# A change to a kernel

A Trainium2 kernel in Tile for eight cores. Each change is traced through the code before it is run; then its result is given, and at the end why.

## The inputs

From the reference program:

~~~python
kernel_name = 'mk_recurrent_d1_jaxref_r2_8f5a67'
_drawn_inputs = setup_float32
def setup_float32(seed: int=0):
    np.random.seed(seed)
    _w = jnp.asarray
    def _L0_attn_setup():
        import jax, jax.numpy as jnp
        import numpy as np
        from jax import lax
        B, S, H = (8, 2048, 512)
        key = jax.random.key(0)
        ks = jax.random.split(key, 9)
        x = jax.random.normal(ks[0], (B, S, H), dtype=jnp.float32)
        time_decay = jax.random.normal(ks[1], (H,), dtype=jnp.float32) * 0.01
        time_mix_k = jnp.ones((H,), dtype=jnp.float32) * 0.5
        time_mix_v = jnp.ones((H,), dtype=jnp.float32) * 0.5
        time_mix_r = jnp.ones((H,), dtype=jnp.float32) * 0.5
        sc = 1.0 / np.sqrt(H)
        Wk = jax.random.uniform(ks[2], (H, H), jnp.float32, -sc, sc)
        Wv = jax.random.uniform(ks[3], (H, H), jnp.float32, -sc, sc)
        Wr = jax.random.uniform(ks[4], (H, H), jnp.float32, -sc, sc)
        Wo = jax.random.uniform(ks[5], (H, H), jnp.float32, -sc, sc)
        return {'x': x, 'time_decay': time_decay, 'time_mix_k': time_mix_k, 'time_mix_v': time_mix_v, 'time_mix_r': time_mix_r, 'Wk': Wk, 'Wv': Wv, 'Wr': Wr, 'Wo': Wo}
    _L0_attn_in = _L0_attn_setup()
    def _L0_ffn_setup():
        import jax, jax.numpy as jnp
        import numpy as np
        INT8_MAX = 127.0
        def _absmax_scale(x, axes):
            amax = jnp.max(jnp.abs(x), axis=axes, keepdims=True)
            return jnp.maximum(amax, 1e-12) / INT8_MAX
        key = jax.random.key(0)
        k1, k2 = jax.random.split(key)
        lhs = jax.random.normal(k1, (4, 4096, 512), dtype=jnp.float32)
        rhs = jax.random.normal(k2, (512, 512), dtype=jnp.float32)
        return {'lhs': lhs, 'rhs': rhs}
    _L0_ffn_in = _L0_ffn_setup()
    _d = {'L0_attn_x': _L0_attn_in['x'], 'L0_attn_time_decay': _L0_attn_in['time_decay'], 'L0_attn_time_mix_k': _L0_attn_in['time_mix_k'], 'L0_attn_time_mix_v': _L0_attn_in['time_mix_v'], 'L0_attn_time_mix_r': _L0_attn_in['time_mix_r'], 'L0_attn_Wk': _L0_attn_in['Wk'], 'L0_attn_Wv': _L0_attn_in['Wv'], 'L0_attn_Wr': _L0_attn_in['Wr'], 'L0_attn_Wo': _L0_attn_in['Wo'], 'L0_ffn_rhs': _L0_ffn_in['rhs']}
    _x0 = _d['L0_attn_x']
    _d['L0_attn_x'] = jax.random.normal(jax.random.fold_in(jax.random.key(0), 1), (8, 2048, 512), dtype=_x0.dtype)
    del _x0
    return _d
def setup_float32(seed=0):
    import zlib
    import numpy as np
    out = dict(_drawn_inputs(seed))
    spreads = {'L0_attn_time_mix_k': (0.5, 0.2),
     'L0_attn_time_mix_v': (0.5, 0.2),
     'L0_attn_time_mix_r': (0.5, 0.2)}
    factors = {'L0_attn_time_decay': 8.0}
    for name, (base, spread) in spreads.items():
        noise = np.random.default_rng([zlib.crc32(name.encode()), seed]).standard_normal(out[name].shape)
        drawn = base * np.exp(spread * noise) if base else spread * noise
        out[name] = jnp.asarray(drawn.astype(out[name].dtype))
    for name, factor in factors.items():
        out[name] = (out[name] * factor).astype(out[name].dtype)
    return out
def setup_inputs():
    return {k: jnp.asarray(v).astype(jnp.bfloat16) for k, v in setup_float32(0).items()}
~~~

## The kernel

This version passes the check below.

~~~python
from concourse import mybir
import concourse.bass as bass
from concourse.masks import make_identity
from concourse.libnrt import PhysicalAddress
from concourse.replica_groups import get_dma_mask_from_physical, logical_to_physical_core_id
A = mybir.AluOpType
AF = mybir.ActivationFunctionType
AX = mybir.AxisListType
BF, F16, F32 = mybir.dt.bfloat16, mybir.dt.float16, mybir.dt.float32
ET = mybir.EngineType
POOL, SP = ET.Pool, ET.SP
MAGIC = 1536.0
EPS = 2.0 ** -20
GROUPS = [(0, 1)] + [(t, 2) for t in range(1, 15, 2)] + [(15, 1)]
NGR = len(GROUPS)
def input_shard_spec():
    return {"L0_attn_x": (("core_a", "core_b", "hbm"), None, None)}
def kernel(tc, ins, outs):
    with tc.manual_schedule(engines={ET.PE, ET.DVE, ET.Activation, ET.Pool, ET.SP}):
        body(tc, ins, outs)
def body(tc, ins, outs):
    nc = tc.nc
    V, S, G, T = nc.vector, nc.scalar, nc.gpsimd, nc.tensor
    out = outs[0]
    x_d = ins["L0_attn_x"]
    with tc.sbuf_pool(name="const", bufs=1) as cp, tc.sbuf_pool(name="xp", bufs=1) as xp, \
            tc.sbuf_pool(name="wk", bufs=2) as wk, \
            tc.psum_pool(name="pt", bufs=2) as pt, tc.psum_pool(name="pm", bufs=3) as pm:
        wp_cm = tc.sbuf_pool(name="prep", bufs=1)
        wp = wp_cm.__enter__()
        vec = cp.tile([12, 128], BF, name="vec")
        xs = xp.tile([128, 16, 512], BF, name="xs")
        def load_vec(eng, i, nm):
            eng.dma_start(out=vec[4 * i:4 * i + 4, :], in_=ins[nm][:].rearrange("(b p) -> b p", p=128))
        def load_x(a, b):
            nc.sync.dma_start(out=xs[:, a:b, :], in_=x_d[0, a * 128:b * 128, :].rearrange("(t p) c -> p t c", p=128))
        wn = {}
        def load_w(k, nm):
            w = wp.tile([128, 4, 512], BF, name=f"w{k}")
            nc.sync.dma_start(out=w[:], in_=ins[nm][:, :].rearrange("(b p) c -> p b c", p=128))
            wn[k] = w
        load_x(0, 1)
        load_vec(S, 0, "L0_attn_time_decay")
        load_vec(nc.sync, 1, "L0_attn_time_mix_v")
        load_vec(S, 2, "L0_attn_time_mix_r")
        load_w("r", "L0_attn_Wr")
        load_x(1, 3)
        load_w("o", "L0_attn_Wo")
        load_w("q", "L0_ffn_rhs")
        load_w("v", "L0_attn_Wv")
        load_x(3, 5)
        load_x(5, 9)
        load_x(9, 16)
        idh = cp.tile([128, 128], F16, name="idh")
        make_identity(nc, idh[:])
        idb = cp.tile([128, 128], BF, name="idb")
        V.tensor_copy(idb[:], idh[:])
        magic = cp.tile([128, 1], F32, name="magic")
        V.memset(magic[:], MAGIC)
        mhalf = cp.tile([128, 2], F32, name="mhalf")
        V.memset(mhalf[:], -0.5)
        zero = wp.tile([128, 512], BF, name="zero")
        V.memset(zero[:], 0.0)
        junk = cp.tile([128, 1], F32, name="junk")
        def warm(n):
            ps = pm.tile([128, 2, 512], F32, name="mm")
            for _ in range(n):
                T.matmul(ps[:, 0, :], lhsT=zero[:, :128], rhs=zero[:], start=True, stop=True)
        dec = cp.tile([128, 4], F32, name="dec")
        e1 = cp.tile([128, 4], F32, name="e1")
        tm = cp.tile([128, 8], F32, name="tm")
        sm = cp.tile([128, 8], F32, name="sm")
        ta = cp.tile([128, 8], F32, name="ta")
        ti = cp.tile([128, 8], F32, name="ti")
        rho = cp.tile([128, 8], F32, name="rho")
        tah = cp.tile([128, 4], F32, name="tah")
        def cols():
            pv = pt.tile([128, 12], BF, name="pv", tag="tp", bufs=1)
            T.transpose(pv[:], vec[:], idb[:12, :12])
            S.activation(e1[:], pv[:, 0:4], AF.Exp)
            S.activation(dec[:], e1[:], AF.Exp, scale=-1.0)
            S.activation(junk[:], magic[:], AF.Silu)
            V.tensor_copy(tm[:], pv[:, 4:12])
            G.tensor_tensor(sm[:], tm[:], tm[:], op=A.mult)
            G.tensor_scalar(sm[:], sm[:], EPS * EPS, 2.0 * EPS, op0=A.is_lt, op1=A.mult)
            G.tensor_tensor(ta[:], tm[:], sm[:], op=A.add)
            G.tensor_scalar(rho[:], tm[:], -1.0, 1.0, op0=A.mult, op1=A.add)
            V.reciprocal(ti[:], ta[:])
            G.tensor_tensor(rho[:], rho[:], ti[:], op=A.mult)
            G.tensor_tensor(rho[:, 0:4], rho[:, 0:4], dec[:], op=A.subtract)
            G.tensor_tensor(rho[:, 4:8], rho[:, 4:8], dec[:], op=A.subtract)
            G.tensor_scalar(tah[:], ta[:, 0:4], 0.5, 0.0, op0=A.mult, op1=A.add)
        D = [dict() for _ in range(NGR)]
        def bn(g):
            t0, n = GROUPS[g]
            mv = D[g]["mv"] = wk.tile([128, 2, 2], F32, name="mv", bufs=3)
            for t in range(n):
                bs = wk.tile([128, 6], F32, name="bs", bufs=4)
                V.bn_stats(bs[:], xs[:, t0 + t, :])
                V.bn_aggr(mv[:, t, :], bs[:])
        def norm(g, eng):
            t0, n = GROUPS[g]
            d = D[g]
            mv = d["mv"]
            ve = wk.tile([128, 2], F32, name="ve")
            G.tensor_scalar(ve[:, :n], mv[:, :n, 1], 1.0, 1e-5, op0=A.mult, op1=A.add)
            rstd = wk.tile([128, 2], F32, name="rstd")
            G.tensor_tensor(rstd[:, :n], ve[:, :n], mhalf[:, :n], op=A.pow)
            xn = d["xn"] = wk.tile([128, 2, 512], F16, name="xn", bufs=3)
            if eng is V:
                for t in range(n):
                    V.tensor_scalar(xn[:, t, :], xs[:, t0 + t, :], mv[:, t, 0:1], rstd[:, t:t + 1], op0=A.subtract, op1=A.mult)
                return
            nm = wk.tile([128, 2], F32, name="nm")
            G.tensor_scalar(nm[:, :n], mv[:, :n, 0], -1.0, 0.0, op0=A.mult, op1=A.add)
            for t in range(n):
                G.tensor_scalar(xn[:, t, :], xs[:, t0 + t, :], nm[:, t:t + 1], rstd[:, t:t + 1], op0=A.add, op1=A.mult)
        def amax(g):
            n = GROUPS[g][1]
            d = D[g]
            am = wk.tile([128, 2], F32, name="am")
            V.tensor_reduce(am[:, :n], d["xn"][:, :n, :], axis=AX.X, op=A.max, apply_absolute_value=True)
            ls = d["ls"] = wk.tile([128, 2], F32, name="ls", bufs=4)
            V.tensor_scalar(ls[:, :n], am[:, :n], 1e-12, 1.0 / 127.0, op0=A.max, op1=A.mult)
            c = d["c"] = wk.tile([128, 2], F32, name="c")
            V.reciprocal(c[:, :n], ls[:, :n])
        def quant(g):
            n = GROUPS[g][1]
            d = D[g]
            q = d["q"] = wk.tile([128, 2, 512], F16, name="q")
            for t in range(n):
                S.activation(q[:, t, :], d["xn"][:, t, :], AF.Identity, bias=magic[:], scale=d["c"][:, t:t + 1])
        def tr(g, src, hbs, ps):
            n = GROUPS[g][1]
            for hb in hbs:
                for t in range(n):
                    T.transpose(ps[:, hb, t * 128:(t + 1) * 128], D[g][src][:, t, hb * 128:(hb + 1) * 128], idh[:])
        def tx(g):
            d = D[g]
            d["tx"] = pt.tile([128, 4, 256], F16, name="ps", tag="tp", bufs=1)
            tr(g, "xn", range(4), d["tx"])
        def scan_init(g):
            d = D[g]
            d["st"] = wk.tile([128, 4, 258], F16, name="st", bufs=3)
            d["vi"] = wk.tile([128, 4, 256], BF, name="vi")
            d["ri"] = wk.tile([128, 4, 256], BF, name="ri")
        def carry(g):
            if g == 0:
                V.memset(D[g]["st"][:, :, 1:2], 0.0)
            else:
                pn = GROUPS[g - 1][1] * 128
                G.tensor_copy(D[g]["st"][:, :, 1:2], D[g - 1]["st"][:, :, 1 + pn:2 + pn])
        def scan(g, hb):
            d = D[g]
            N = GROUPS[g][1] * 128
            init = 0.0 if g == 0 else D[g - 1]["st"][:, hb, 1 + GROUPS[g - 1][1] * 128:2 + GROUPS[g - 1][1] * 128]
            V.tensor_tensor_scan(d["st"][:, hb, 2:2 + N], dec[:, hb:hb + 1].to_broadcast([128, N]), d["tx"][:, hb, :N], init, op0=A.mult, op1=A.add)
        def premix(g, nm, hb, eng):
            d = D[g]
            N = GROUPS[g][1] * 128
            k = {"vi": 0, "ri": 4}[nm]
            o, i, sc = d[nm][:, hb, :N], d["st"][:, hb, 1:1 + N], rho[:, k + hb:k + hb + 1]
            if eng is S:
                S.activation(o, i, AF.Copy, scale=sc)
            else:
                eng.tensor_scalar(o, i, sc, 1.0, op0=A.mult, op1=A.mult)
        def mix(g, nm):
            d = D[g]
            N = GROUPS[g][1] * 128
            V.tensor_tensor(d[nm][:, :, :N], d[nm][:, :, :N], d["st"][:, :, 2:2 + N], op=A.add)
        def tq(g):
            N = GROUPS[g][1] * 128
            d = D[g]
            d["qt"] = wk.tile([128, 4, 256], F16, name="qt")
            ps = pt.tile([128, 4, 256], F16, name="ps", tag="tq", bufs=1)
            tr(g, "q", range(4), ps)
            S.activation(d["qt"][:, :, :N], ps[:, :, :N], AF.Copy, bias=-MAGIC)
        WrT = cp.tile([128, 4, 512], BF, name="WrT")
        WoT = wp.tile([128, 4, 512], BF, name="WoT")
        Gm = cp.tile([128, 4, 512], BF, name="Gm")
        Wq = cp.tile([128, 4, 512], BF, name="Wq")
        ra = cp.tile([128, 4], F32, name="ra")
        rc = cp.tile([128, 4], F32, name="rc")
        rsc = cp.tile([128, 4], F32, name="rsc")
        rq = wp.tile([128, 4, 512], F16, name="rq")
        rd = wp.tile([128, 4, 512], BF, name="rd")
        def transpose_w(src, hp, dst):
            ps = pm.tile([128, 2, 512], BF, name="mm")
            for h in range(2):
                hb = 2 * hp + h
                for ob in range(4):
                    T.transpose(ps[:, h, ob * 128:(ob + 1) * 128], src[:, ob, hb * 128:(hb + 1) * 128], idb[:])
            dst(hp, ps)
        def to(w):
            return lambda hp, ps: S.copy(w[:, 2 * hp:2 * hp + 2, :], ps[:])
        def wr_evac(hp, ps):
            for h in range(2):
                hb = 2 * hp + h
                S.activation(WrT[:, hb, :], ps[:, h, :], AF.Copy, scale=ta[:, 4 + hb:5 + hb])
        wq_ps = {}
        def wq_hold(hp, ps):
            wq_ps[hp] = ps
        def wquant(hp):
            sl = slice(2 * hp, 2 * hp + 2)
            V.tensor_reduce(ra[:, sl], wq_ps[hp][:], axis=AX.X, op=A.max, apply_absolute_value=True)
            V.tensor_scalar(rsc[:, sl], ra[:, sl], 1e-12, 1.0 / 127.0, op0=A.max, op1=A.mult)
            V.reciprocal(rc[:, sl], rsc[:, sl])
            for h in range(2):
                ob = 2 * hp + h
                S.activation(rq[:, ob, :], wq_ps[hp][:, h, :], AF.Identity, bias=magic[:], scale=rc[:, ob:ob + 1])
            for h in range(2):
                ob = 2 * hp + h
                G.tensor_scalar(rd[:, ob, :], rq[:, ob, :], -MAGIC, rsc[:, ob:ob + 1], op0=A.add, op1=A.mult)
        g_ps = {}
        def gmm(hp):
            ps = g_ps[hp] = pm.tile([128, 2, 512], F32, name="mm")
            for h in range(2):
                hb = 2 * hp + h
                for jb in range(4):
                    T.matmul(ps[:, h, :], lhsT=wn["v"][:, jb, hb * 128:(hb + 1) * 128], rhs=WoT[:, jb, :], start=(jb == 0), stop=(jb == 3))
        def gevac(hp):
            for h in range(2):
                hb = 2 * hp + h
                S.activation(Gm[:, hb, :], g_ps[hp][:, h, :], AF.Copy, scale=tah[:, hb:hb + 1])
        def mm(g, src, w):
            n = GROUPS[g][1]
            ps = D[g]["mm", src] = pm.tile([128, 2, 512], F32, name="mm")
            for t in range(n):
                for hb in range(4):
                    T.matmul(ps[:, t, :], lhsT=D[g][src][:, hb, t * 128:(t + 1) * 128], rhs=w[:, hb, :], start=(hb == 0), stop=(hb == 3))
        def silu(g):
            d = D[g]
            gg = d["gg"] = wk.tile([128, 2, 512], BF, name="gg")
            for t in range(GROUPS[g][1]):
                S.activation(gg[:, t, :], d["mm", "qt"][:, t, :], AF.Silu, scale=d["ls"][:, t:t + 1])
        def tanh(g):
            d = D[g]
            n = GROUPS[g][1]
            th = d["th"] = wk.tile([128, 2, 512], BF, name="th")
            S.activation(th[:, :n, :], d["mm", "ri"][:, :n, :], AF.Tanh, scale=0.5)
        def epi1(g):
            d = D[g]
            n = GROUPS[g][1]
            t1 = d["t1"] = wk.tile([128, 2, 512], BF, name="t1")
            V.scalar_tensor_tensor(t1[:, :n, :], d["th"][:, :n, :], 1.0, d["mm", "vi"][:, :n, :], op0=A.add, op1=A.mult)
        def epi2(g):
            d = D[g]
            n = GROUPS[g][1]
            V.tensor_tensor(d["t1"][:, :n, :], d["t1"][:, :n, :], d["gg"][:, :n, :], op=A.mult)
        def resid(g, eng):
            t0, n = GROUPS[g]
            o = xs[:, t0:t0 + n, :]
            eng.tensor_tensor(o, D[g]["t1"][:, :n, :], o, op=A.add)
        warm(6)
        bn(0)
        norm(0, V)
        cols()
        warm(2)
        tx(0)
        transpose_w(wn["r"], 0, wr_evac)
        transpose_w(wn["r"], 1, wr_evac)
        scan_init(0)
        carry(0)
        for hb in range(4):
            scan(0, hb)
            premix(0, "ri", hb, V)
            premix(0, "vi", hb, G)
        mix(0, "ri")
        bn(1)
        norm(1, G)
        transpose_w(wn["o"], 0, to(WoT))
        transpose_w(wn["o"], 1, to(WoT))
        transpose_w(wn["q"], 0, wq_hold)
        wquant(0)
        transpose_w(wn["q"], 1, wq_hold)
        wquant(1)
        mix(0, "vi")
        amax(0)
        quant(0)
        gmm(0)
        gevac(0)
        mm(0, "ri", WrT)
        tanh(0)
        tx(1)
        gmm(1)
        gevac(1)
        tq(0)
        bn(2)
        norm(2, G)
        amax(1)
        quant(1)
        def slot(s, fin):
            n1, n2, n3 = s + 1 < NGR, s + 2 < NGR, s + 3 < NGR
            if s:
                silu(s - 1)
            if n1:
                scan_init(s + 1)
                carry(s + 1)
                for hb in range(4):
                    scan(s + 1, hb)
                    premix(s + 1, "ri", hb, S)
                    premix(s + 1, "vi", hb, G)
            if s:
                mm(s, "ri", WrT)
                tanh(s)
            else:
                transpose_w(rd, 0, to(Wq))
                transpose_w(rd, 1, to(Wq))
            if n1:
                tq(s + 1)
            if s:
                fin(s - 1)
            if n3:
                bn(s + 3)
                norm(s + 3, G)
            mm(s, "vi", Gm)
            if n2:
                tx(s + 2)
            if n1:
                mix(s + 1, "ri")
                mix(s + 1, "vi")
            if n2:
                amax(s + 2)
                quant(s + 2)
            epi1(s)
            mm(s, "qt", Wq)
        slot(0, None)
        wp_cm.__exit__(None, None, None)
        with tc.sbuf_pool(name="land", bufs=1, reuse_waits="tile") as lp:
            land = [lp.tile([128, 7, n, 512], BF, name=f"l{k}") for k, (t0, n) in enumerate(GROUPS)]
            with tc.collective(replica_groups=[list(range(8))], shared_outs=[t[:] for t in land], sems=NGR) as cc:
                def send(k):
                    t0, n = GROUPS[k]
                    o = xs[:, t0:t0 + n, :]
                    for arm in tc.SwitchCoreId([POOL, SP], n=128):
                        rank = arm.logical % 8
                        base = arm.logical - rank
                        phys = [logical_to_physical_core_id(base + r, arm.node_id_4) for r in range(8)]
                        dst = PhysicalAddress.from_phys(phys[0] % 128, node_id=arm.node_id_4)
                        masks = {r: get_dma_mask_from_physical(phys[r], phys[0]) for r in range(1, 8)}
                        rows = slice(t0 * 128, (t0 + n) * 128)
                        if rank:
                            cc.remote_dma(land[k][:, rank - 1, :, :], o, remote_sem=cc.sems[k], pid=dst.pnc, routing_id=dst.rid, dma_engine_mask=masks[rank])
                        else:
                            if k == 0:
                                cc.wait_entry_barrier(synchronizes=[])
                            nc.sync.dma_start(out=out[0, rows, :].rearrange("(t p) c -> p t c", p=128), in_=o)
                            cc.wait_inc(cc.sems[k], sum(m.bit_count() for m in masks.values()), acquire=[land[k][:]])
                            for t in range(n):
                                nc.sync.dma_start(out=out[1:8, (t0 + t) * 128:(t0 + t + 1) * 128, :].rearrange("r p c -> p r c"), in_=land[k][:, :, t, :])
                def fin(g):
                    epi2(g)
                    resid(g, G if g < NGR - 2 else V)
                    send(g)
                for s in range(1, NGR):
                    slot(s, fin)
                silu(NGR - 1)
                fin(NGR - 1)
~~~

## The check

Each version is built for the chip and then run in the instruction-level simulator with its race detector on. The run must end, and the outputs must be finite and agree with the reference within bounds. A version can fail by a data race, a semaphore race, a deadlock, NaN or inf, wrong values, a read of memory that it has not written, or a refusal by the build. The simulator fills memory that was never written with NaN and refuses most reads of bytes that still belong to an earlier tile. Tile gives a tile its slot at its first write; tiles of one tag take their slots in the order in which the code first writes them, while other ready work may be reordered; a deadlock over slots is found when the kernel is built.

## Change 1, to the kernel above

~~~diff
--- before.py
+++ after.py
@@ -73,6 +73,9 @@
         ta = cp.tile([128, 8], F32, name="ta")
         ti = cp.tile([128, 8], F32, name="ti")
         rho = cp.tile([128, 8], F32, name="rho")
+        dcs = [cp.tile([128, 4, 2], F16, name=f"dc{i}") for i in range(2)]
+        for dc in dcs:
+            G.memset(dc[:], 0.0)
         tah = cp.tile([128, 4], F32, name="tah")
         def cols():
             pv = pt.tile([128, 12], BF, name="pv", tag="tp", bufs=1)
@@ -94,10 +97,11 @@
         def bn(g):
             t0, n = GROUPS[g]
             mv = D[g]["mv"] = wk.tile([128, 2, 2], F32, name="mv", bufs=3)
-            for t in range(n):
-                bs = wk.tile([128, 6], F32, name="bs", bufs=4)
-                V.bn_stats(bs[:], xs[:, t0 + t, :])
-                V.bn_aggr(mv[:, t, :], bs[:])
+            bs = [wk.tile([128, 6], F32, name="bs", bufs=4) for _ in range(n)]
+            for t in range(n):
+                V.bn_stats(bs[t][:], xs[:, t0 + t, :])
+            for t in range(n):
+                V.bn_aggr(mv[:, t, :], bs[t][:])
         def norm(g, eng):
             t0, n = GROUPS[g]
             d = D[g]
@@ -115,13 +119,15 @@
             G.tensor_scalar(nm[:, :n], mv[:, :n, 0], -1.0, 0.0, op0=A.mult, op1=A.add)
             for t in range(n):
                 G.tensor_scalar(xn[:, t, :], xs[:, t0 + t, :], nm[:, t:t + 1], rstd[:, t:t + 1], op0=A.add, op1=A.mult)
-        def amax(g):
+        def amax(g, between=(lambda: None, lambda: None)):
             n = GROUPS[g][1]
             d = D[g]
             am = wk.tile([128, 2], F32, name="am")
             V.tensor_reduce(am[:, :n], d["xn"][:, :n, :], axis=AX.X, op=A.max, apply_absolute_value=True)
+            between[0]()
             ls = d["ls"] = wk.tile([128, 2], F32, name="ls", bufs=4)
             V.tensor_scalar(ls[:, :n], am[:, :n], 1e-12, 1.0 / 127.0, op0=A.max, op1=A.mult)
+            between[1]()
             c = d["c"] = wk.tile([128, 2], F32, name="c")
             V.reciprocal(c[:, :n], ls[:, :n])
         def quant(g):
@@ -148,13 +154,17 @@
             if g == 0:
                 V.memset(D[g]["st"][:, :, 1:2], 0.0)
             else:
-                pn = GROUPS[g - 1][1] * 128
-                G.tensor_copy(D[g]["st"][:, :, 1:2], D[g - 1]["st"][:, :, 1 + pn:2 + pn])
+                last = D[g - 1]["st"][:, :, 1 + GROUPS[g - 1][1] * 128]
+                G.tensor_tensor(dcs[g % 2][:, :, 0], last, dec[:], op=A.mult)
+                G.tensor_copy(D[g]["st"][:, :, 1], last)
+        def carry_in(g):
+            if g:
+                tx = D[g]["tx"][:, :, 0:2]
+                V.tensor_tensor(tx, tx, dcs[g % 2][:], op=A.add)
         def scan(g, hb):
             d = D[g]
             N = GROUPS[g][1] * 128
-            init = 0.0 if g == 0 else D[g - 1]["st"][:, hb, 1 + GROUPS[g - 1][1] * 128:2 + GROUPS[g - 1][1] * 128]
-            V.tensor_tensor_scan(d["st"][:, hb, 2:2 + N], dec[:, hb:hb + 1].to_broadcast([128, N]), d["tx"][:, hb, :N], init, op0=A.mult, op1=A.add)
+            V.tensor_tensor_scan(d["st"][:, hb, 2:2 + N], dec[:, hb:hb + 1].to_broadcast([128, N]), d["tx"][:, hb, :N], 0.0, op0=A.mult, op1=A.add)
         def premix(g, nm, hb, eng):
             d = D[g]
             N = GROUPS[g][1] * 128
@@ -164,10 +174,10 @@
                 S.activation(o, i, AF.Copy, scale=sc)
             else:
                 eng.tensor_scalar(o, i, sc, 1.0, op0=A.mult, op1=A.mult)
-        def mix(g, nm):
+        def mix(g, nm, eng=V):
             d = D[g]
             N = GROUPS[g][1] * 128
-            V.tensor_tensor(d[nm][:, :, :N], d[nm][:, :, :N], d["st"][:, :, 2:2 + N], op=A.add)
+            eng.tensor_tensor(d[nm][:, :, :N], d[nm][:, :, :N], d["st"][:, :, 2:2 + N], op=A.add)
         def tq(g):
             N = GROUPS[g][1] * 128
             d = D[g]
@@ -265,6 +275,8 @@
             scan(0, hb)
             premix(0, "ri", hb, V)
             premix(0, "vi", hb, G)
+        scan_init(1)
+        carry(1)
         mix(0, "ri")
         bn(1)
         norm(1, G)
@@ -294,12 +306,16 @@
             if s:
                 silu(s - 1)
             if n1:
-                scan_init(s + 1)
-                carry(s + 1)
+                carry_in(s + 1)
                 for hb in range(4):
                     scan(s + 1, hb)
                     premix(s + 1, "ri", hb, S)
-                    premix(s + 1, "vi", hb, G)
+                if n2:
+                    scan_init(s + 2)
+                    carry(s + 2)
+                for hb in range(4):
+                    premix(s + 1, "vi", hb, S if hb < 3 else G)
+                mix(s + 1, "vi", G)
             if s:
                 mm(s, "ri", WrT)
                 tanh(s)
@@ -316,13 +332,13 @@
             mm(s, "vi", Gm)
             if n2:
                 tx(s + 2)
-            if n1:
-                mix(s + 1, "ri")
-                mix(s + 1, "vi")
             if n2:
-                amax(s + 2)
+                amax(s + 2, (lambda: mix(s + 1, "ri"), lambda: epi1(s)))
                 quant(s + 2)
-            epi1(s)
+            else:
+                if n1:
+                    mix(s + 1, "ri")
+                epi1(s)
             mm(s, "qt", Wq)
         slot(0, None)
         wp_cm.__exit__(None, None, None)
~~~

### Trace

1. The hunks, in the diff's order.
- `dcs`: two F16 tiles [128, 4, 2] in `const`, zeroed on Pool.
- `bn`: the `bs` tiles go into a list. All `bn_stats` come first, then all `bn_aggr`, with tag `bs` at 4 buffers.
- `amax`: two callbacks run between its three Vector operations.
- `carry`: Pool writes `dcs[g % 2][:, :, 0]` and `st[:, :, 1]`.
- `carry_in`: Vector adds `dcs` into `tx[:, :, 0:2]`, which is PSUM, F16.
- `scan`: its initial value is always 0.0.
- `mix`: gains an engine argument.
- Before slot 0: `scan_init(1)` and `carry(1)` are issued early.
- `slot`: `carry_in(s+1)`, then scans, then `carry(s+2)`. Three of the four `vi` premixes go to ScalarE, and the `vi` mix goes to Pool.
- Slot tail: `mix(s+1, "ri")` and `epi1(s)` run inside `amax(s+2)`, or plainly when `n2` is false.

2. `dcs` and its bytes. Each tile is 4*2*2 = 16 bytes per partition. Both columns are zeroed by `G.memset(dc[:], 0.0)`; column 0 is rewritten by `carry`, and column 1 stays 0. Group 1 uses tile 1, group 2 tile 0, group 3 tile 1. `carry(3)` sits in slot 1, after the scans of group 2; `carry_in(1)`, the earlier reader of tile 1, was in slot 0. Tile draws that write-after-read edge from the accesses, so no value is overwritten early. The names are distinct, so the two tiles do not share one slot.

3. `bn`. For n = 2 two `bs` tiles are live, and 4 slots serve the tag. For n = 1 one is live. Each `bn_aggr` reads `bs[t]`, written in the loop before it. Nothing is left unwritten.

4. Does `carry` read a written column? With `GROUPS[0] = (0, 1)`, `carry(1)` reads column 1 + 128 = 129. `scan(0)` writes `2:2 + 128`, so columns 2 to 129 exist. For a pair, column 257 is the last of `2:258` in a 258-wide tile. The integer index makes `last` [128, 4], matching `dec[:]`. Both inputs of the Pool multiply are in SBUF.

5. Slots of `st`, 3 buffers. In slot s, `carry(s+2)` makes the first write of `st[s+2]`, reusing `st[s-1]`. The readers of `st[s-1]` are its premixes and mixes in slot s-2 and `carry(s)` in the same slot. For s = 1, `st[3]` reuses `st[0]`, whose readers, its premixes, `mix(0, "ri")`, `mix(0, "vi")` and `carry(1)`, all stand before slot 0. No cycle arises.

6. Slots of `vi` and `ri`, 2 buffers. `vi[s+1]` is first written in slot s and reuses `vi[s-1]`, read by `mm(s-1, "vi")` in slot s-1. `ri[s+1]` reuses `ri[s-1]`, read by `mm(s-1, "ri")`; for s = 1 that read precedes slot 0. Declaring the tiles a slot earlier takes no space, because a slot is given at first write.

7. Can the in-order queues block each other? In slot s Pool runs `carry(s+2)`, which waits for the Vector scans of s+1; those wait for `tx(s+1)` from PE and `carry(s+1)` from the previous slot. Pool then takes the hb = 3 premix and the `vi` mix, which waits on three ScalarE premixes that precede `tanh(s)`. Those wait on scans only. On Vector, the reduce of `amax(s+2)` waits for `norm(s+2, G)` from slot s-1 (or from before slot 0), then `epi1(s)` waits for `mm(s, "vi")`. That matmul's inputs come from the previous slot, and PE ahead of it needs only `tq(s+1)` inputs, already quantized. The waits all point backwards.

8. The `mm` tag, 3 buffers. From slot 1 on, the order is ri, vi, qt. `vi[s+1]` reuses `vi[s]`, read by `epi1(s)`, still in slot s. In slot 0 `epi1(0)` follows `mm(0, "vi", Gm)` in the text, and `d["th"]` exists from `tanh(0)`.

9. Last trips. At s = 7, NGR = 9, so `n1` holds and `n2` does not: no `carry(9)` is formed, and the `else` branch runs `mix(8, "ri")` and `epi1(7)`. At s = 8 only `epi1(8)` runs. No list index leaves `D`.

10. Arithmetic of the carry. The scan computes dec*state + x. Adding dec*last to x at column 0 and starting from 0 gives the same first value, and column 1 gains 0. The added F16 rounding is about 2^-11 relative, in a value whose `st` output is already F16. Values would hold.

11. Is the destination of `carry_in` legal? The line is `V.tensor_tensor(tx, tx, dcs[g % 2][:], op=A.add)`, with `d["tx"] = pt.tile([128, 4, 256], F16, ...)`. Here VectorE writes a 2-byte dtype into PSUM. Before the change, Vector and Pool only read `tx` or never touched it, and the other F16 or BF PSUM tiles were written by PE transposes alone. PE transposes may write the input dtype; the PSUM page's dtype rule names no such exemption for VectorE.

12. The Trainium skill's PSUM page states that a write starting in PSUM from VectorE must have a 4-byte dtype, and that the compiler back end's verifier checks this at a static address. Only a register-held offset slips through. Here the offsets are Python constants (`0:2`, hb stride 256), so the address is static.

13. Does the pair close it? On hardware, `tensor_tensor` sends 2-byte elements two at a time, and the run `0:2` is even and starts on a 4-byte boundary (row stride 512 bytes). Input `dcs` has adjacent pairs too, and there are 8 elements in all. The stored values would therefore be right if the instruction reached the chip. That cures the data and not the dtype rule, which looks at the dtype of the writer.

14. One PSUM tensor input (`tx`) and one SBUF input (`dcs`) keep the limit of a single PSUM tensor input. Ordering against PE's `tx(s+2)` comes from the `tp` tag with one buffer. Only the output dtype stands open.

15. Weighing. Slots, queues, values and bounds close. The one rule broken on the page is the F16 VectorE write to PSUM at a static address, and a refusal comes at build, before any run. The doubt is whether the build applies that rule to aligned pairs, since the pair form is otherwise sound. The forecast is a refusal of `carry_in`.

Verdict before the run: the build refuses it (chance of passing: 42 in 100).

### Result

The version passed the check.

## Why change 1 passed

A near version was refused by the build:

~~~text
ValueError: I-395: Engine Pool is invalid for TensorScalarPtr instruction. Must be DVE. A scalar_tensor_tensor runs only on the Vector engine (DVE), and the compiler refuses the program. Use nc.vector.scalar_tensor_tensor
~~~

From that version to this one (the hunks that bear on the fault; one other is left out):

~~~diff
--- before.py
+++ after.py
@@ -74,4 +74,7 @@
         ti = cp.tile([128, 8], F32, name="ti")
         rho = cp.tile([128, 8], F32, name="rho")
+        dcs = [cp.tile([128, 4, 2], F16, name=f"dc{i}") for i in range(2)]
+        for dc in dcs:
+            G.memset(dc[:], 0.0)
         tah = cp.tile([128, 4], F32, name="tah")
         def cols():
@@ -152,11 +155,15 @@
                 V.memset(D[g]["st"][:, :, 1:2], 0.0)
             else:
-                pn = GROUPS[g - 1][1] * 128
-                G.tensor_copy(D[g]["st"][:, :, 1:2], D[g - 1]["st"][:, :, 1 + pn:2 + pn])
+                last = D[g - 1]["st"][:, :, 1 + GROUPS[g - 1][1] * 128]
+                G.tensor_tensor(dcs[g % 2][:, :, 0], last, dec[:], op=A.mult)
+                G.tensor_copy(D[g]["st"][:, :, 1], last)
+        def carry_in(g):
+            if g:
+                tx = D[g]["tx"][:, :, 0:2]
+                V.tensor_tensor(tx, tx, dcs[g % 2][:], op=A.add)
         def scan(g, hb):
             d = D[g]
             N = GROUPS[g][1] * 128
-            init = 0.0 if g == 0 else D[g - 1]["st"][:, hb, 1 + GROUPS[g - 1][1] * 128:2 + GROUPS[g - 1][1] * 128]
-            V.tensor_tensor_scan(d["st"][:, hb, 2:2 + N], dec[:, hb:hb + 1].to_broadcast([128, N]), d["tx"][:, hb, :N], init, op0=A.mult, op1=A.add)
+            V.tensor_tensor_scan(d["st"][:, hb, 2:2 + N], dec[:, hb:hb + 1].to_broadcast([128, N]), d["tx"][:, hb, :N], 0.0, op0=A.mult, op1=A.add)
         def premix(g, nm, hb, eng):
             d = D[g]
@@ -168,13 +175,8 @@
             else:
                 eng.tensor_scalar(o, i, sc, 1.0, op0=A.mult, op1=A.mult)
-        def mix1(g, nm, hb, eng):
+        def mix(g, nm, eng=V):
             d = D[g]
             N = GROUPS[g][1] * 128
-            k = {"vi": 0, "ri": 4}[nm]
-            eng.scalar_tensor_tensor(d[nm][:, hb, :N], d["st"][:, hb, 1:1 + N], rho[:, k + hb:k + hb + 1], d["st"][:, hb, 2:2 + N], op0=A.mult, op1=A.add)
-        def mix(g, nm):
-            d = D[g]
-            N = GROUPS[g][1] * 128
-            V.tensor_tensor(d[nm][:, :, :N], d[nm][:, :, :N], d["st"][:, :, 2:2 + N], op=A.add)
+            eng.tensor_tensor(d[nm][:, :, :N], d[nm][:, :, :N], d["st"][:, :, 2:2 + N], op=A.add)
         def tq(g):
             N = GROUPS[g][1] * 128
@@ -303,10 +307,14 @@
                 silu(s - 1)
             if n1:
-                scan_init(s + 1)
-                carry(s + 1)
+                carry_in(s + 1)
                 for hb in range(4):
                     scan(s + 1, hb)
                     premix(s + 1, "ri", hb, S)
-                    mix1(s + 1, "vi", hb, G)
+                if n2:
+                    scan_init(s + 2)
+                    carry(s + 2)
+                for hb in range(4):
+                    premix(s + 1, "vi", hb, S if hb < 3 else G)
+                mix(s + 1, "vi", G)
             if s:
                 mm(s, "ri", WrT)
~~~

The likeliest break was `V.tensor_tensor(tx, tx, dcs[g % 2][:], op=A.add)`: VectorE writes F16 into PSUM at a static address. The Trainium skill says the back end's verifier requires a 4-byte dtype there; this build accepted the line, so page and result disagree, and the run does not show why. The page also says that `tensor_tensor` stores 2-byte elements correctly where they lie next to each other in the output and in every tensor input, and each innermost run of the output is even in length and starts on a 4-byte boundary. `tx[:, :, 0:2]` has runs of two, 512 bytes apart, and `dcs` is [128, 4, 2] with its second column left at 0.0, so column 1 gains nothing. A chip run is not run here.

The other risk was the `vi` work moved between engines. The near version did it with `eng.scalar_tensor_tensor(...)`, called as `mix1(s + 1, "vi", hb, G)`, and the build refused Pool for it. By the message, `scalar_tensor_tensor` runs only on the Vector engine; that rule decides the near case. Here the work is split: `premix(s + 1, "vi", hb, S if hb < 3 else G)`, then `mix(s + 1, "vi", G)`, a plain `tensor_tensor` with SBUF operands. The base kernel already issued `tensor_tensor` and the `tensor_scalar` of `premix` on Pool. The remaining `scalar_tensor_tensor`, in `epi1`, stays on `V`.

The trace in hindsight. Step 12 went wrong, and step 15 rested on it. Step 12 took the skill page's verifier sentence to cover `V.tensor_tensor(tx, tx, dcs[g % 2][:], op=A.add)`, with "Only a register-held offset slips through", and step 15 forecast a refusal from it, though it left a doubt. The rule is on the page, but the build did not refuse this line. Step 13 already had the counts for sound data: runs of two, rows 512 bytes apart, 8 elements per partition. It then assumed that "the dtype rule, which looks at the dtype of the writer" would decide. The unused zero column in `dcs` showed a pair being formed on purpose, though that could not prove acceptance.

Step 7 followed `mix(s + 1, "vi", G)` only for queue order; no step asked whether Pool may run it, which is the near version's ground. The base kernel's Pool `tensor_tensor` calls answer that.

Three smaller corrections. Step 10 counts one added F16 rounding; there are two, in `dcs` and in the sum. Step 7 says the ScalarE premixes wait on scans only; they also wait for the slot's earlier reader, `mm(s - 1, "vi", Gm)`, and for column 1 of `st`, which `carry(s + 1)` copies. Step 7 also says that PE ahead of `mm(s, "vi", Gm)` needs only the inputs of `tq(s + 1)`; from slot 1 on `mm(s, "ri", WrT)` stands ahead too, and in slot 0 the two `transpose_w(rd, ...)` calls, whose inputs also come from earlier code.

To carry over. When a change moves fused work to Pool, check each instruction separately: `scalar_tensor_tensor` is refused there, while `tensor_tensor` and `tensor_scalar` on SBUF operands were accepted. For a 2-byte VectorE write to PSUM, count whether every run is made of aligned pairs; the page's dtype rule alone did not forecast this build.
